# A change to a kernel

A Trainium2 kernel in raw Bass. Each change is traced through the code before it is run; then its result is given, and at the end why.

## The inputs

From the reference program:

~~~python
kernel_name = 'mk_macaron_d1_jaxref_r8_7475c8'
~~~

The reference program's inputs, by name, type and shape:

~~~text
L0_attn_x: float32 [2, 512, 256]
L0_attn_Wq: float32 [256, 128]
L0_attn_Wk: float32 [256, 128]
L0_attn_Wkg1: float32 [256, 16]
L0_attn_Wkg2: float32 [16, 128]
L0_attn_bkg2: float32 [128]
L0_attn_Wv: float32 [256, 256]
L0_attn_Wg: float32 [256, 256]
L0_attn_bg: float32 [256]
L0_attn_Wo: float32 [256, 256]
L0_attn_ln1_w: float32 [256]
L0_attn_ln2_w: float32 [256]
L0_attn_W1: float32 [256, 704]
L0_attn_W3: float32 [256, 704]
L0_attn_W2: float32 [704, 256]
L0_ffn_weight: float32 [256, 256]
L0_ffn_bias: float32 [256]
~~~

## The kernel

This version passes the check below. Parts that the changes do not touch are left out, as marked.

~~~python
from collections import Counter
from contextlib import ExitStack
import numpy as np
import concourse.bass as bass
from concourse import mybir
F32 = mybir.dt.float32
BF16 = mybir.dt.bfloat16
F16 = mybir.dt.float16
ALU = mybir.AluOpType
ACT = mybir.ActivationFunctionType
AX = mybir.AxisListType
P = 128
B, L, D = 2, 512, 256
KC = D // P
H = 16
KD = D // 2 // H
HD = D // H
RANK = 16
HID = 704
FULL = HID // P
LAST = HID - FULL * P
OCT = P // H
QMAX = 127.0
OFFSET = 1536.0
ROUND = 12582912.0 + 0x6600
EPS = 1e-5
NORMALIZER = 16.0
KSCALE = float(D // H) ** -0.5
TABLES = {"exp": "natural_log_exp_and_others", "silu": "silu_and_others"}
TILES = B * L // P
UNITS = [(0, 0, 1), (0, 1, 1), (0, 2, 2), (1, 0, 2), (1, 2, 1), (1, 3, 1)]
NU = len(UNITS)
WIDEST = P * max(count for _, _, count in UNITS)
def whole(block):
    return block.bitcast(F16).rearrange("p (n two) -> p n two", two=2)[:, :, 0]
def batch(u):
    return UNITS[u][0]
def count(u):
    return UNITS[u][2]
def width(u):
    return P * UNITS[u][2]
def first_tile(u):
    b, first, _ = UNITS[u]
    return b * (L // P) + first
def tiles_of(u):
    return first_tile(u), first_tile(u) + count(u)
def tiles(u):
    return slice(*tiles_of(u))
def tokens(u):
    return slice(P * first_tile(u), P * first_tile(u) + width(u))
def own(u):
    _, first, _ = UNITS[u]
    return slice(P * first, P * first + width(u))
ORDER = (0, 2, 4, 6, 1, 3, 5, 7)
GROUP = 4
NG = HD // GROUP
JOINED = [(1024 if u else 512) // width(u) for u in range(NU)]
SCANS = [HD // n for n in JOINED]
CONTINUED = [u for u in range(NU) if UNITS[u][1]]
SHARED = {5: 0}
BIG = 4000.0
PAIRS = 3
def stages(text):
    return [tuple(int(w) if w.isdigit() else w for w in stage.split()) for stage in text.split(",")]
STAGES = {
    "sync": stages(
        "x 0, x 1, x 2, wload kg, x 3, wload wv, x 4, wload wkq, x 5, wload wgo, wload w13, wload w2, load 0 0, "
        "load 0 2, load 0 4, load 0 6, load 0 1, load 0 3, load 0 5, load 0 7, load 1 0, load 1 2, load 1 4, load "
        "1 6, load 1 1, load 1 3, load 1 5, load 1 7, load 2 0, load 2 2, load 2 4, load 2 6, load 2 1, load 2 3, "
        "load 2 5, load 2 7, load 3 0, load 3 2, load 3 4, load 3 6, load 3 1, load 3 3, load 3 5, load 3 7, load "
        "4 0, load 4 2, load 4 4, load 4 6, load 4 1, load 4 3, load 4 5, load 4 7, load 5 0, load 5 2, load 5 4, "
        "load 5 6, load 5 1, load 5 3, load 5 5, load 5 7, store 0, store 1, store 2, store 3, store 4, store 5"),
    "gpsimd": stages(
        "bias, xb 0, xb 1, xb 2, xb 3, xs 1 0, nbz, wvc, xs 1 1, xs 1 2, nm 0, xb 4, xs 1 3, xs 1 4, nm 1, decay "
        "0, xb 5, kv 0 0, kv 0 2, kv 0 4, kv 0 6, xs 1 5, kv 0 1, nrs 3, kv 0 3, kv 0 5, nm 2, nm 3, decay 1, kv "
        "0 7, nrs 4, kv 1 0, kv 1 2, kv 1 4, kv 1 6, kv 1 1, kv 1 3, kv 1 5, kv 1 7, nm 4, decay 2, kv 2 0, kv 2 "
        "2, kv 2 4, kv 2 6, mrs 0, nrs 5, kv 2 1, kv 2 3, nm 5, skip 0, kv 2 5, kv 2 7, kv 3 0, kv 3 2, decay 3, "
        "kv 3 4, mrs 1, kv 3 6, kv 3 1, kv 3 3, kv 3 5, kv 3 7, kv 4 0, mrs 2, kv 4 2, kv 4 4, kv 4 6, kv 4 1, kv "
        "4 3, kv 4 5, kv 4 7, decay 4, kv 5 0, kv 5 2, kv 5 4, skip 1, skip 2, kv 5 6, kv 5 1, decay 5, kv 5 3, "
        "kv 5 5, kv 5 7, x2b 0, mrs 3, mrs 4, x2b 1, x2b 2, skip 3, mrs 5, skip 4, skip 5, xs 2 0, xs 2 1, xs 2 "
        "2, x2b 3, x2b 4, xs 2 3, x2b 5, xs 2 4, xs 2 5"),
    "vector": stages(
        "consts, stats 1 0, stats 1 1, wmax, wround, wqT, amax 1 0, amax 1 1, stats 1 2, stats 1 3, vsum, ffn 1 "
        "0, stats 1 4, moments 0, amax 1 2, norm1 0, amax 1 3, ffn 1 1, stats 1 5, moments 1, ffn 1 2, amax 1 4, "
        "norm1 1, moments 2, ffn 1 3, norm1 2, amax 1 5, ffn 1 4, moments 3, scan 0 0, moments 4, scan 0 1, qs 0 "
        "0, qs 0 1, scan 0 2, scan 0 3, qs 0 2, qs 0 3, ffn 1 5, carry 1 0, og 0, scan 1 0, on 0, qs 1 0, carry 1 "
        "1, res 0, scan 1 1, qs 1 1, moments 5, carry 2 0, og 1, scan 2 0, on 1, scan 2 1, res 1, qs 2 0, qs 2 1, "
        "carry 2 1, hid 0 0, hid 0 1, scan 2 2, hid 0 2, scan 2 3, qs 2 2, qs 2 3, x2 0, scan 3 0, stats 2 0, og "
        "2, on 2, qs 3 0, hid 1 0, res 2, scan 3 1, hid 1 1, scan 3 2, qs 3 1, hid 1 2, scan 3 3, qs 3 2, qs 3 3, "
        "carry 4 0, x2 1, hid 2 0, carry 4 1, scan 4 0, og 3, hid 2 1, on 3, hid 2 2, scan 4 1, res 3, carry 5 0, "
        "carry 5 1, qs 4 0, qs 4 1, stats 2 1, scan 5 0, og 4, x2 2, amax 2 0, on 4, stats 2 2, qs 5 0, res 4, "
        "hid 3 0, scan 5 1, hid 3 1, qs 5 1, hid 3 2, amax 2 1, amax 2 2, og 5, on 5, x2 3, res 5, hid 4 0, hid 4 "
        "1, hid 4 2, stats 2 3, x2 4, hid 5 0, hid 5 1, stats 2 4, ffn 2 0, hid 5 2, amax 2 3, amax 2 4, ffn 2 1, "
        "x2 5, stats 2 5, ffn 2 2, amax 2 5, ffn 2 3, ffn 2 4, ffn 2 5"),
    "scalar": stages(
        "cen 1 0, cen 1 1, wround, wdiag, round 1 0, round 1 1, wqT, hws, xqT 1 0, xqT 1 1, cen 1 2, cen 1 3, cen "
        "1 4, gw, nrs 0, round 1 2, xnT 1 0, xqT 1 2, v 0, round 1 3, nrs 1, z 0, xqT 1 3, round 1 4, k 0, xnT 1 "
        "1, cen 1 5, xqT 1 4, nrs 2, k 1, z 1, v 1, a 0, xnT 1 2, table silu, g 0, g 1, g 2, round 1 5, xin 0, "
        "norm1 3, v 2, xqT 1 5, xnT 1 3, table exp, a 1, osq 0, z 2, xin 1, rstd 0, k 2, norm1 4, xin 2, xnT 1 4, "
        "k 3, z 3, sq 0, v 3, a 2, v 4, osq 1, k 4, norm2 0, z 4, rstd 1, table silu, g 3, norm1 5, xnT 2 0, g 4, "
        "silu 0 0, xnT 1 5, sq 1, xin 3, silu 0 1, silu 0 2, xin 4, table exp, a 3, v 5, k 5, norm2 1, z 5, osq "
        "2, xnT 2 1, rstd 2, table silu, silu 1 0, silu 1 1, sq 2, norm2 2, g 5, xnT 2 2, silu 1 2, silu 2 0, "
        "table exp, a 4, osq 3, table silu, silu 2 1, table exp, rstd 3, table silu, silu 2 2, table exp, a 5, "
        "cen 2 0, sq 3, norm2 3, osq 4, xin 5, xnT 2 3, cen 2 1, rstd 4, table silu, silu 3 0, sq 4, cen 2 2, "
        "norm2 4, silu 3 1, silu 3 2, osq 5, xnT 2 4, round 2 0, round 2 1, table exp, rstd 5, sq 5, table silu, "
        "silu 4 0, round 2 2, norm2 5, silu 4 1, silu 4 2, xnT 2 5, cen 2 3, xqT 2 0, xqT 2 1, silu 5 0, silu 5 "
        "1, silu 5 2, cen 2 4, round 2 3, xqT 2 2, round 2 4, cen 2 5, xqT 2 3, xqT 2 4, round 2 5, xqT 2 5"),
    "tensor": stages(
        "warm0 14, wquant, wscale, xqT 1 0, xqT 1 1, ffn 1 0, warm 5, gatew, warm 5, xnT 1 0, ffn 1 1, xqT 1 2, v "
        "0, ffn 1 2, kz 0, xqT 1 3, warm 8, xnT 1 1, ffn 1 3, q 0, xqT 1 4, kz 1, ffn 1 4, v 1, xnT 1 2, g 0, g "
        "1, g 2, v 2, xqT 1 5, xnT 1 3, kz 2, ffn 1 5, sum 0 0, sum 0 1, q 1, var 0, kz 3, wo 0, xnT 1 4, v 3, "
        "sum 1 0, v 4, kz 4, sum 1 1, q 2, g 3, var 1, xnT 2 0, wo 1, g 4, xnT 1 5, up 0 0, up 0 1, up 0 2, v 5, "
        "kz 5, down 0 0, down 0 1, down 0 2, sum 2 0, sum 2 1, q 3, xnT 2 1, var 2, up 1 0, wo 2, up 1 1, g 5, "
        "down 1 0, down 1 1, xnT 2 2, up 1 2, up 2 0, down 1 2, sum 3 0, sum 3 1, q 4, up 2 1, var 3, up 2 2, wo "
        "3, down 2 0, down 2 1, sum 4 0, sum 4 1, q 5, xnT 2 3, down 2 2, var 4, up 3 0, wo 4, up 3 1, up 3 2, "
        "sum 5 0, sum 5 1, xnT 2 4, down 3 0, var 5, down 3 1, down 3 2, wo 5, up 4 0, up 4 1, up 4 2, xnT 2 5, "
        "down 4 0, down 4 1, xqT 2 0, xqT 2 1, down 4 2, up 5 0, up 5 1, ffn 2 0, up 5 2, down 5 0, xqT 2 2, ffn "
        "2 1, down 5 1, down 5 2, ffn 2 2, xqT 2 3, xqT 2 4, ffn 2 3, ffn 2 4, xqT 2 5, ffn 2 5"),
}
ROTATING = (4, 5, 6, 7)
Q_BANK, O_BANK = 2, 3
PARTS = [min(NG, SCANS[u]) for u in range(NU)]
def keys_of(s):
    if s[0] in ("sum", "q", "warm", "warm0"):
        return []
    if s[0] == "wquant":
        return [("wqT", k) for k in range(KC)]
    if s[0] == "wscale":
        return [("ws",)]
    if s[0] == "up":
        return [("upa", *s[1:]), ("upb", *s[1:])]
    if s[0] == "down":
        return [("x2", s[1])]
    return [s]
def bank_plan():
    plan, fills, last, n = {}, {}, {}, 0
    used = {number: i - len(ROTATING) for i, number in enumerate(ROTATING)}
    left = Counter(key for s in STAGES["tensor"] for key in keys_of(s))
    held = set()
    for at, s in enumerate(STAGES["tensor"]):
        def idle():
            return min((number for number in ROTATING if number not in held), key=used.get)
        if s[0] == "warm":
            plan[("warm", at)] = (idle(), 0, last.get(idle()))
        for key in keys_of(s):
            n += 1
# ... lines 147 to 157 left out
PLAN = bank_plan()
def macaron_block(nc, x, w_ffn, small, gate, w_v, w_kq, w_go, w_up, w_down, out):
    ctx = ExitStack()
    with ctx:
        def sb(name, shape, dt=F32):
            return ctx.enter_context(nc.sbuf_tensor(name, shape, dt))
        def sem(name):
            return ctx.enter_context(nc.semaphore(name))
        x_in = sb("x_in", [P, TILES, D])
        x1 = sb("x1", [P, TILES, D])
        xin = sb("xin", [P, TILES, D])
        cen = sb("cen", [P, TILES, D])
        xqT = sb("xqT", [P, KC, B * L], BF16)
        xT = sb("xT", [P, KC, B * L])
        k_sb = sb("k_sb", [P, B * L])
        v_sb = sb("v_sb", [P, 2 * B * L])
        lg = sb("lg", [P, 2, WIDEST])
        rl = sb("rl", [P, 2, WIDEST])
        gs = sb("gs", [P, 2 * B * L])
        gl = sb("gl", [P, 2, WIDEST])
        gl_first = sb("gl_first", [P, 2])
        first = sb("first", [P, 2])
        kv = sb("kv", [P, sum(HD * width(u) for u in range(NU) if u not in SHARED)])
        qs = sb("qs", [P, 2, OCT * WIDEST])
        osq = sb("osq", [P, 2, 2 * WIDEST])
        og = sb("og", [P, 2, 2 * WIDEST])
        sil = sb("sil", [P, 2, 2 * WIDEST])
        hid = sb("hid", [P, 2, FULL * WIDEST])
        hid_last = sb("hid_last", [P, 2, WIDEST])
        wv = sb("wv", [P, KC, D])
        wkq = sb("wkq", [P, 2, KC, P])
        wgo = sb("wgo", [P, 4, D])
        gw = sb("gw", [P, KC, P])
        wup = sb("wup", [P, KC, 2 * HID])
        w2 = sb("w2", [P, FULL + 1, D])
# ... lines 193 to 210 left out
        stats = sb("stats", [P, TILES, 6])
        mv = sb("mv", [P, 3, TILES, 2])
        var = sb("var", [P, 2, TILES])
        amax = sb("amax", [P, 2, TILES])
        xs = sb("xs", [P, 2, TILES])
        inv = sb("inv", [P, 2, TILES])
        nvar = sb("nvar", [P, 2, TILES])
        nrs = sb("nrs", [P, 2, TILES])
        nm = sb("nm", [P, 2, TILES])
        ssum = sb("ssum", [P, TILES])
        mrs = sb("mrs", [P, TILES])
        decay = ctx.enter_context(nc.psum_tensor("bank_decay", [P, 1024], F32))
        bank = [None, None] + [ctx.enter_context(nc.psum_tensor(f"bank{i}", [P, 512], F32)) for i in range(2, 8)]
# ... lines 224 to 234 left out
        pool_step = sem("pool_step")
# ... lines 236 to 268 left out
        first_ready = sem("first_ready")
        xin_ready = sem("xin_ready")
        g_ready = sem("g_ready")
        kv_ready = sem("kv_ready")
        scanned = sem("scanned")
        carried = sem("carried")
        qs_ready = sem("qs_ready")
# ... lines 276 to 318 left out
        def to_fill(key):
            number, _, former = PLAN[key]
            if former:
                nc.tensor.wait_ge(*emptied_by(former))
                if former[0] == "kz":
                    nc.tensor.wait_ge(rl_ready, former[1] + 1)
            return bank[number], filled[number]
        def complete(eng, key):
            number, fills, _ = PLAN[key]
            eng.wait_ge(filled[number], fills)
            return bank[number]
        def rows_of(a, u):
            b, first, count = UNITS[u]
            return a[b, first * P:(first + count) * P, :].rearrange("(i p) c -> p i c", p=P)
        def all_of(a, u):
            return a[:, tiles(u), :].rearrange("p i c -> p (i c)")
        def gated(u):
            return gs[:, 2 * tokens(u).start:2 * tokens(u).stop]
        def segments(u):
            base = sum(HD * width(v) for v in range(SHARED.get(u, u)))
            return kv[:, base:base + HD * width(u)].rearrange("p (s n) -> p s n", n=width(u))
        def values(u):
            return v_sb[:, 2 * tokens(u).start:2 * tokens(u).stop]
        def nth_pair(u, c):
            return OCT * u + ORDER.index(c) + 1
        def pair(c):
            at = 2 * ORDER.index(c)
            return slice(at, at + 2)
        def quads(g):
            return slice(GROUP * g, GROUP * g + GROUP)
        def products(u, par):
            return qs[:, par, 0:OCT * width(u)].rearrange("p (s n) -> p s n", n=width(u))
        def scans_before(u):
            return sum(SCANS[:u])
        def halves_before(u):
            return 2 * sum(v < u for v in CONTINUED)
        def queries(u):
            return bank[Q_BANK][:, 0:width(u)]
        w_gate, w_out = wgo[:, 0:2, :], wgo[:, 2:4, :]
        wk, wq = wkq[:, 0, :, :], wkq[:, 1, :, :]
        w1, w3, wl = wup[:, :, 0:FULL * P], wup[:, :, FULL * P:2 * FULL * P], wup[:, :, 2 * FULL * P:2 * HID]
        bz, lnw = smalls[:, 0:1], smalls[:, 1:5].rearrange("p (i k) -> p i k", i=2)
        bgc, half_bias = smalls[:, 5:7], smalls[:, 7:7 + D]
        block = ctx.enter_context(nc.Block())
        @block.sync
        def _(sync):
            for s in STAGES["sync"]:
                if s[0] == "x":
                    u = s[1]
                    sync.dma_start(x_in[:, tiles(u), :], rows_of(x, u)).then_inc(x_loaded[u], 16)
# ... lines 369 to 382 left out
                elif s[0] == "load":
                    _, u, c = s
                    sync.wait_ge(v_ready, u + 1)
                    if u in SHARED and c == ORDER[0]:
                        former = SHARED[u]
                        sync.wait_ge(qs_ready, NG * (former + 1))
                        sync.wait_ge(carried, halves_before(former + 2))
                    if u >= 2:
                        sync.wait_ge(kv_ready, nth_pair(u - 2, c))
                    n = 2 * width(u)
                    src = values(u)[c::OCT, :]
# ... lines 394 to 401 left out
        def _(pool):
# ... lines 403 to 418 left out
            steps = 0
            def step():
                nonlocal steps
                steps += 1
                return steps
            for s in STAGES["gpsimd"]:
# ... lines 425 to 428 left out
                elif s[0] == "nbz":
                    pool.wait_ge(small_loaded, 16)
                    pool.tensor_scalar(nbz[:, :], bz[:, :], -1.0, 0.0, ALU.mult, ALU.add).then_inc(nbz_ready, 1)
                elif s[0] == "wvc":
                    pool.wait_ge(vsum_ready, 1)
# ... lines 434 to 446 left out
                elif s[0] == "xs":
                    _, st, u = s
                    pool.wait_ge(moments_ready[st], u + 1)
                    pool.tensor_scalar(var[:, st - 1, tiles(u)], mv[:, 2 * st - 2, tiles(u), 1], 1.0, EPS, ALU.mult, ALU.add
                                       ).then_inc(pool_step, 1)
                    pool.wait_ge(pool_step, step())
                    pool.tensor_tensor(var[:, st - 1, tiles(u)], var[:, st - 1, tiles(u)], half_exp[:, 0, 0:count(u)], ALU.pow
                                       ).then_inc(pool_step, 1)
                    pool.wait_ge(pool_step, step())
                    pool.wait_ge(amax_ready[st], u + 1)
                    pool.tensor_tensor(xs[:, st - 1, tiles(u)], amax[:, st - 1, tiles(u)], var[:, st - 1, tiles(u)], ALU.mult
                                       ).then_inc(pool_step, 1)
                    pool.wait_ge(pool_step, step())
                    pool.tensor_scalar(xs[:, st - 1, tiles(u)], xs[:, st - 1, tiles(u)], 1.0 / QMAX, 1e-12, ALU.mult, ALU.max
                                       ).then_inc(xs_ready[st], 1)
                elif s[0] == "nrs":
                    u = s[1]
                    pool.wait_ge(nvar_ready, u + 1)
                    pool.tensor_tensor(nrs[:, :, tiles(u)], nvar[:, :, tiles(u)], half_exp[:, :, 0:count(u)], ALU.pow
                                       ).then_inc(nrs_ready[u], 1)
                elif s[0] == "nm":
                    u = s[1]
                    pool.wait_ge(nrs_ready[u], 1)
                    for r in range(2):
                        ins = pool.tensor_tensor(nm[:, r, tiles(u)], mv[:, 1, tiles(u), 0], nrs[:, r, tiles(u)], ALU.mult)
                    ins.then_inc(pool_step, 1)
                    pool.wait_ge(pool_step, step())
                    pool.tensor_scalar(nm[:, :, tiles(u)], nm[:, :, tiles(u)], -1.0, 0.0, ALU.mult, ALU.add
                                       ).then_inc(nm_ready, 1)
                elif s[0] == "kv":
                    _, u, c = s
                    T = width(u)
                    pool.wait_ge(k_ready, u + 1)
                    pool.wait_ge(v_spread[u % 2][c], 16 * (u // 2 + 1))
                    both = segments(u)[:, pair(c), :]
                    pool.tensor_tensor(both, both, k_sb[:, tokens(u)].unsqueeze(1).broadcast_to([P, 2, T]), ALU.mult
                                       ).then_inc(kv_ready, 1)
                elif s[0] == "decay":
                    u = s[1]
                    T = width(u)
                    pool.wait_ge(rl_ready, u + 1)
                    pool.wait_ge(ln_ready, u + 1)
                    if u >= 2:
                        pool.wait_ge(a_ready, u - 1)
                    pool.tensor_tensor(gl_first[:, u % 2:u % 2 + 1], lg[:, u % 2, 0:1], rl[:, u % 2, 0:1], ALU.add)
                    pool.tensor_tensor(gl[:, u % 2, 1:T], lg[:, u % 2, 1:T], rl[:, u % 2, 1:T], ALU.add
                                       ).then_inc(gl_ready, 1)
                elif s[0] == "mrs":
                    u = s[1]
                    pool.wait_ge(ssum_ready, u + 1)
                    pool.tensor_scalar(mrs[:, tiles(u)], ssum[:, tiles(u)], 1.0 / D, EPS, ALU.mult, ALU.add
                                       ).then_inc(pool_step, 1)
                    pool.wait_ge(pool_step, step())
                    pool.tensor_tensor(mrs[:, tiles(u)], mrs[:, tiles(u)], half_exp[:, 0, 0:count(u)], ALU.pow).then_inc(mrs_ready, 1)
                elif s[0] == "skip":
                    u = s[1]
                    pool.wait_ge(res_ready, u + 1)
                    pool.tensor_tensor(x1[:, tiles(u), :], x1[:, tiles(u), :], xin[:, tiles(u), :], ALU.add
                                       ).then_inc(skip_ready, 1)
                elif s[0] == "x2b":
                    u = s[1]
                    pool.wait_ge(x2_ready, u + 1)
# ... lines 509 to 513 left out
        def _(act):
# ... lines 515 to 518 left out
            steps = 0
            def step():
                nonlocal steps
                steps += 1
                return steps
            for s in STAGES["scalar"]:
# ... lines 525 to 560 left out
                elif s[0] == "xqT":
                    _, st, u = s
                    T = width(u)
# ... lines 564 to 566 left out
                elif s[0] == "nrs":
                    u = s[1]
                    act.wait_ge(nvar_ready, u + 1)
                    act.activation(nrs[:, :, tiles(u)], nvar[:, :, tiles(u)], ACT.Ln).then_inc(scalar_step, 1)
                    act.wait_ge(scalar_step, step())
                    act.activation(nrs[:, :, tiles(u)], nrs[:, :, tiles(u)], ACT.Exp, scale=-0.5).then_inc(nrs_ready[u], 1)
                elif s[0] == "norm1":
                    u = s[1]
# ... lines 575 to 579 left out
                elif s[0] == "xnT":
                    _, st, u = s
                    T = width(u)
# ... lines 583 to 589 left out
                elif s[0] == "z":
                    u = s[1]
                    T = width(u)
# ... lines 593 to 604 left out
                elif s[0] == "a":
                    u = s[1]
                    T = width(u)
                    act.wait_ge(gl_ready, u + 1)
                    if u in CONTINUED:
                        if u - 2 in CONTINUED:
                            act.wait_ge(carried, halves_before(u - 1))
                        act.activation(first[:, u % 2:u % 2 + 1], gl_first[:, u % 2:u % 2 + 1], ACT.Exp,
                                       scale=-1.0 / NORMALIZER).then_inc(first_ready, 1)
                    if u:
                        act.wait_ge(scanned, scans_before(u))
                    decays = decay[:, 0:JOINED[u] * T].rearrange("p (s n) -> p s n", n=T)
                    act.activation(decays, gl[:, u % 2, 0:T].unsqueeze(1).broadcast_to([P, JOINED[u], T]), ACT.Exp,
                                   scale=-1.0 / NORMALIZER).then_inc(a_ready, 1)
                elif s[0] == "v":
                    u = s[1]
                    T = width(u)
                    pb = complete(act, s)
                    act.activation(values(u), pb[:, 0:2 * T], ACT.Copy).then_inc(v_ready, 1)
                elif s[0] == "k":
                    u = s[1]
                    T = width(u)
# ... lines 627 to 635 left out
                elif s[0] == "g":
                    u = s[1]
                    T = width(u)
# ... lines 639 to 643 left out
                elif s[0] == "osq":
                    u = s[1]
                    T = width(u)
                    act.wait_ge(summed, 2 * (u + 1))
                    if u >= 2:
                        complete(act, ("var", u - 2))
                    act.activation(osq[:, u % 2, 0:2 * T], bank[O_BANK][:, 0:2 * T], ACT.Square).then_inc(osq_ready, 1)
                elif s[0] == "rstd":
                    u = s[1]
                    T = width(u)
# ... lines 654 to 663 left out
                elif s[0] == "mrs":
                    u = s[1]
                    act.wait_ge(ssum_ready, u + 1)
                    act.activation(mrs[:, tiles(u)], ssum[:, tiles(u)], ACT.Ln, scale=1.0 / D, bias=epsc[:, :]
                                   ).then_inc(scalar_step, 1)
                    act.wait_ge(scalar_step, step())
                    act.activation(mrs[:, tiles(u)], mrs[:, tiles(u)], ACT.Exp, scale=-0.5).then_inc(mrs_ready, 1)
                elif s[0] == "norm2":
                    u = s[1]
# ... lines 673 to 676 left out
                elif s[0] == "silu":
                    _, u, n = s
                    T = width(u)
# ... lines 680 to 690 left out
        def _(pe):
            def project(dst, weights, u):
                for k in range(KC):
                    mm = pe.matmul(dst, weights[k], xT[:, k, tokens(u)], start=(k == 0), stop=(k == KC - 1))
                return mm
            for at, s in enumerate(STAGES["tensor"]):
# ... lines 697 to 728 left out
                elif s[0] in ("xqT", "xnT"):
                    kind, st, u = s
                    T = width(u)
# ... lines 732 to 745 left out
                elif s[0] == "ffn":
# ... lines 747 to 752 left out
                    for i in range(count(u)):
                        rows = slice(tokens(u).start + i * P, tokens(u).start + i * P + P)
                        for k in range(KC):
                            mm = pe.matmul(pb[:, i * D:i * D + D], xqT[:, k, rows], wqT[:, k, :],
                                           start=(k == 0), stop=(k == KC - 1))
                    mm.then_inc(full, 1)
                elif s[0] == "kz":
                    u = s[1]
                    T = width(u)
# ... lines 762 to 767 left out
                elif s[0] == "v":
                    u = s[1]
                    T = width(u)
                    pe.wait_ge(wv_ready, 2)
                    pe.wait_ge(xT_ready[1], u + 1)
                    pb, full = to_fill(s)
                    for t in range(2):
                        mm = project(pb[:, t * T:t * T + T], [wv[:, k, t * P:t * P + P] for k in range(KC)], u)
                    mm.then_inc(full, 1)
                elif s[0] == "q":
                    u = s[1]
                    T = width(u)
                    pe.wait_ge(xT_ready[1], u + 1)
                    pe.wait_ge(loaded["wkq"], 16)
                    if u:
                        pe.wait_ge(qs_ready, NG * u)
                    project(queries(u), [wq[:, k, :] for k in range(KC)], u).then_inc(q_ready, 1)
                elif s[0] == "g":
                    u = s[1]
                    T = width(u)
                    pe.wait_ge(loaded["wgo"], 16)
                    pe.wait_ge(xT_ready[1], u + 1)
                    pb, full = to_fill(s)
                    for t in range(2):
                        mm = project(pb[:, t * T:t * T + T], [w_gate[:, k, t * P:t * P + P] for k in range(KC)], u)
                    mm.then_inc(full, 1)
                elif s[0] == "sum":
                    _, u, par = s
                    T = width(u)
                    if u == 0 and par == 0:
                        pe.wait_ge(matrices_ready, 3)
                    if u and par == 0:
                        pe.wait_ge(og_ready, u)
                    pe.wait_ge(qs_ready, NG * u + 2 * (par + 1))
                    for i in range(GROUP):
                        mm = pe.matmul(bank[O_BANK][32 * i:32 * i + 32, 0:2 * T], pick[:, par, :],
                                       products(u, par)[:, 2 * i:2 * i + 2, :].rearrange("p t n -> p (t n)"),
                                       start=(par == 0), stop=(par == 1), tile_position=(0, 32 * i))
                    mm.then_inc(summed, 1)
                elif s[0] == "var":
                    u = s[1]
                    T = width(u)
# ... lines 810 to 815 left out
                elif s[0] == "wo":
                    u = s[1]
                    T = width(u)
# ... lines 819 to 826 left out
                elif s[0] == "up":
                    _, u, n = s
                    T = width(u)
# ... lines 830 to 840 left out
                elif s[0] == "down":
                    _, u, n = s
                    T = width(u)
# ... lines 844 to 862 left out
        def _(dve):
            steps = 0
            def step():
                nonlocal steps
                steps += 1
                return steps
            def moments(src, which, u, done):
                for i in range(*tiles_of(u)):
                    ins = dve.bn_stats(stats[:, i, :], src[:, i, :])
                ins.then_inc(vector_step, 1)
                dve.wait_ge(vector_step, step())
                for i in range(*tiles_of(u)):
                    ins = dve.bn_aggr(mv[:, which, i, :], stats[:, i, :])
                ins.then_inc(done, 1)
            for s in STAGES["vector"]:
                if s[0] == "consts":
                    dve.memset(zeros[:, :], 0.0).then_inc(zeros_ready, 1)
                    dve.wait_ge(const_step, 6)
                    dve.tensor_reduce(headmean[:, 0:H], ident[:, :].rearrange("p (m h) -> p h m", h=H), AX.X, ALU.add
                                      ).then_inc(vector_step, 1)
                    dve.wait_ge(vector_step, step())
                    dve.tensor_scalar(headmean[:, H:P].rearrange("p (m h) -> p m h", h=H),
                                      headmean[:, 0:H].unsqueeze(1).broadcast_to([P, OCT - 1, H]), 1.0 / HD, None,
                                      ALU.mult).then_inc(vector_step, 1)
                    dve.wait_ge(vector_step, step())
                    dve.tensor_copy(headmean[:, 0:H], headmean[:, H:2 * H]).then_inc(matrices_ready, 1)
                    for par in range(2):
# ... lines 890 to 892 left out
                elif s[0] == "wmax":
                    dve.wait_ge(w_loaded, 16)
                    dve.tensor_reduce(wst[:, 0:2], w_in[:, :, :], AX.X, ALU.max, apply_absolute_value=True
                                      ).then_inc(vector_step, 1)
                    dve.wait_ge(vector_step, step())
                    dve.tensor_scalar(wst[:, 2:4], wst[:, 0:2], 1e-8, 1.0 / QMAX, ALU.max, ALU.mult
                                      ).then_inc(vector_step, 1)
                    dve.wait_ge(vector_step, step())
                    dve.reciprocal(wst[:, 4:6], wst[:, 2:4]).then_inc(wscale_ready, 1)
                elif s[0] == "wround":
# ... lines 903 to 905 left out
                elif s[0] == "wqT":
                    pb = complete(dve, ("wqT", 1))
                    dve.tensor_scalar(wqT[:, 1, :], pb[:, 0:D], -OFFSET, None, ALU.add).then_inc(wqT_ready[1], 1)
                elif s[0] == "vsum":
                    dve.wait_ge(loaded["wv"], 16)
# ... lines 911 to 913 left out
                    ins.then_inc(vector_step, 1)
                    dve.wait_ge(vector_step, step())
                    dve.tensor_scalar(vsum[:, :], vsum[:, :], -1.0 / HD, None, ALU.mult).then_inc(vsum_ready, 1)
                elif s[0] == "stats":
                    _, st, u = s
# ... lines 919 to 931 left out
                elif s[0] == "xqT":
                    _, st, u = s
                    T = width(u)
                    pb = complete(dve, s)
                    dve.tensor_scalar(xqT[:, :, tokens(u)], pb[:, 0:KC * T].rearrange("p (k n) -> p k n", k=KC),
                                      -OFFSET, None, ALU.add).then_inc(xqT_ready[st], 1)
                elif s[0] == "xnT":
                    _, st, u = s
                    T = width(u)
# ... lines 941 to 947 left out
                elif s[0] == "v":
                    u = s[1]
                    T = width(u)
                    pb = complete(dve, s)
                    dve.tensor_copy(values(u), pb[:, 0:2 * T]).then_inc(v_ready, 1)
                elif s[0] == "amax":
# ... lines 954 to 957 left out
                    dve.wait_ge(amax_ready[st], u + 1)
                    dve.reciprocal(inv[:, st - 1, tiles(u)], amax[:, st - 1, tiles(u)]).then_inc(vector_step, 1)
                    dve.wait_ge(vector_step, step())
                    dve.tensor_scalar(inv[:, st - 1, tiles(u)], inv[:, st - 1, tiles(u)], -QMAX, -EPS ** -0.5 * 1e12,
                                      ALU.mult, ALU.max).then_inc(inv_ready[st], 1)
                elif s[0] == "round":
                    _, st, u = s
# ... lines 965 to 969 left out
                elif s[0] == "ffn":
# ... lines 971 to 975 left out
                    for i in range(count(u)):
                        tile = first_tile(u) + i
                        ins = dve.scalar_tensor_tensor(out=pb[:, i * D:i * D + D], in0=pb[:, i * D:i * D + D],
                                                       scalar=xs[:, st - 1, tile:tile + 1], in1=half_ws[:, :],
                                                       op0=ALU.mult, op1=ALU.mult)
                    ins.then_inc(vector_step, 1)
                    dve.wait_ge(vector_step, step())
                    if st == 1:
                        dve.wait_ge(xb_ready, u + 1)
                        base, dst = x1, x1
                    else:
                        dve.wait_ge(x2b_ready, u + 1)
                        base, dst = xin, x_in
                    dve.tensor_tensor(all_of(dst, u), all_of(base, u), pb[:, 0:count(u) * D], ALU.add
                                      ).then_inc(ffn_done[st], 1)
                elif s[0] == "moments":
                    u = s[1]
                    dve.wait_ge(ffn_done[1], u + 1)
                    moments(x1, 1, u, vector_step)
                    dve.wait_ge(vector_step, step())
                    dve.tensor_scalar(nvar[:, 0, tiles(u)], mv[:, 1, tiles(u), 1], EPS, None, ALU.add)
                    dve.tensor_scalar(nvar[:, 1, tiles(u)], mv[:, 1, tiles(u), 1], 1.0 + EPS, EPS * EPS,
                                      ALU.mult, ALU.add).then_inc(nvar_ready, 1)
                elif s[0] == "norm1":
                    u = s[1]
                    dve.wait_ge(nrs_ready[u], 1)
                    for i in range(*tiles_of(u)):
                        ins = dve.tensor_scalar(cen[:, i, :], x1[:, i, :], mv[:, 1, i, 0:1],
                                                nrs[:, 1, i:i + 1], ALU.subtract, ALU.mult)
                    ins.then_inc(xn_ready[1][u], 1)
                elif s[0] == "carry":
                    _, u, half = s
                    cols = slice(half * HD // 2, (half + 1) * HD // 2)
                    dve.wait_ge(first_ready, CONTINUED.index(u) + 1)
                    dve.wait_ge(kv_ready, OCT * u + OCT // 2 * (half + 1))
                    dve.wait_ge(scanned, scans_before(u - 1) + SCANS[u - 1] // 2 * (half + 1))
                    dve.scalar_tensor_tensor(out=segments(u)[:, cols, 0], in0=segments(u - 1)[:, cols, width(u - 1) - 1],
                                             scalar=first[:, u % 2:u % 2 + 1], in1=segments(u)[:, cols, 0],
                                             op0=ALU.mult, op1=ALU.add).then_inc(carried, 1)
                elif s[0] == "scan":
                    _, u, g = s
                    n = JOINED[u]
                    dve.wait_ge(a_ready, u + 1)
                    if u in CONTINUED:
                        dve.wait_ge(carried, halves_before(u) + 2 * g // SCANS[u] + 1)
                    else:
                        dve.wait_ge(kv_ready, OCT * u + n // 2 * (g + 1))
                    slot = segments(u)[:, n * g:n * g + n, :].rearrange("p s n -> p (s n)")
                    dve.tensor_tensor_scan(slot, decay[:, 0:n * width(u)], slot, 0.0, ALU.mult, ALU.add
                                           ).then_inc(scanned, 1)
                elif s[0] == "qs":
                    _, u, g = s
                    T = width(u)
                    columns = HD // PARTS[u]
                    par, half = divmod(columns * g, OCT)
                    dve.wait_ge(q_ready, u + 1)
                    dve.wait_ge(scanned, scans_before(u) + -(-SCANS[u] * (g + 1) // PARTS[u]))
                    if u:
                        dve.wait_ge(summed, 2 * u - 1 + par)
                    query = queries(u).unsqueeze(1).broadcast_to([P, columns, T])
                    dve.tensor_tensor(products(u, par)[:, half:half + columns, :],
                                      segments(u)[:, columns * g:columns * g + columns, :], query,
                                      ALU.mult).then_inc(qs_ready, NG // PARTS[u])
                elif s[0] == "og":
                    u = s[1]
                    T = width(u)
# ... lines 1042 to 1047 left out
                elif s[0] == "on":
                    u = s[1]
                    T = width(u)
# ... lines 1051 to 1054 left out
                    rows = og[:, u % 2, 0:2 * T].rearrange("p (t n) -> p t n", t=2)
                    dve.tensor_tensor(rows, rows, rstd, ALU.mult).then_inc(on_ready, 1)
                elif s[0] == "res":
                    u = s[1]
# ... lines 1059 to 1062 left out
                elif s[0] == "hid":
                    _, u, n = s
                    T = width(u)
# ... lines 1066 to 1070 left out
                    if n < PAIRS - 1:
                        dve.tensor_tensor(hid[:, u % 2, 2 * n * T:2 * n * T + 2 * T], sil[:, i % 2, 0:2 * T],
                                          pb[:, 0:2 * T], ALU.mult).then_inc(hid_ready, 1)
                    else:
                        pa = complete(dve, ("upa", u, n))
                        dve.tensor_tensor(hid[:, u % 2, 2 * n * T:2 * n * T + T], sil[:, i % 2, 0:T], pb[:, 0:T], ALU.mult)
                        dve.tensor_tensor(hid_last[LAST:P, u % 2, 0:T], sil[LAST:P, i % 2, T:2 * T],
                                          pa[LAST:P, T:2 * T], ALU.mult).then_inc(hid_ready, 1)
                elif s[0] == "x2":
                    u = s[1]
# ... lines 1081 to 1084 left out
def rows(w):
    return w.reshape(-1, P, w.shape[1]).transpose(1, 0, 2)
def by_column(w):
    return w.reshape(-1, H, HD).transpose(0, 2, 1).reshape(-1, D)
def by_halves(w):
    return w.reshape(-1, H, 2, OCT).transpose(0, 2, 1, 3).reshape(-1, D)
# ... lines 1091 to 1098 left out
    up = [L0_attn_W1[:, :cut], L0_attn_W3[:, :cut], L0_attn_W1[:, cut:], L0_attn_W3[:, cut:]]
    down = np.concatenate([L0_attn_W2[:cut], L0_attn_W2[cut:], L0_attn_W2[cut:]], axis=0)
# ... lines 1101 to 1112 left out
def kernel(**inputs):
    import concourse.bacc as bacc
    from concourse.bass_utils import run_bass_kernel_spmd
    nc = bacc.Bacc("TRN2", target_bir_lowering=False, num_devices=1)
    arrays = laid_out(**{name: np.asarray(a) for name, a in inputs.items()})
    args = [nc.dram_tensor(name, a.shape, mybir.dt.from_np(a.dtype), kind="ExternalInput").ap()
            for name, a in arrays.items()]
    out = nc.dram_tensor("out", (B, L, D), F32, kind="ExternalOutput").ap()
    macaron_block(nc, *args, out)
    r = run_bass_kernel_spmd(nc, [arrays], core_ids=[0])
    return r.results[0]["out"]
~~~

## The check

Each version is built for the chip and then run in the instruction-level simulator with its race detector on. The run must end, and the outputs must be finite and agree with the reference within bounds. A version can fail by a data race, a semaphore race, a deadlock, NaN or inf, wrong values, a read of memory that it has not written, or a refusal by the build. The simulator fills memory that was never written with NaN and refuses most reads of bytes that still belong to an earlier tile.

## Change 1, to the kernel above

~~~diff
--- before.py
+++ after.py
@@ -73,25 +73,25 @@
     "gpsimd": stages(
         "bias, xb 0, xb 1, xb 2, xb 3, xs 1 0, nbz, wvc, xs 1 1, xs 1 2, nm 0, xb 4, xs 1 3, xs 1 4, nm 1, decay "
         "0, xb 5, kv 0 0, kv 0 2, kv 0 4, kv 0 6, xs 1 5, kv 0 1, nrs 3, kv 0 3, kv 0 5, nm 2, nm 3, decay 1, kv "
-        "0 7, nrs 4, kv 1 0, kv 1 2, kv 1 4, kv 1 6, kv 1 1, kv 1 3, kv 1 5, kv 1 7, nm 4, decay 2, kv 2 0, kv 2 "
-        "2, kv 2 4, kv 2 6, mrs 0, nrs 5, kv 2 1, kv 2 3, nm 5, skip 0, kv 2 5, kv 2 7, kv 3 0, kv 3 2, decay 3, "
-        "kv 3 4, mrs 1, kv 3 6, kv 3 1, kv 3 3, kv 3 5, kv 3 7, kv 4 0, mrs 2, kv 4 2, kv 4 4, kv 4 6, kv 4 1, kv "
-        "4 3, kv 4 5, kv 4 7, decay 4, kv 5 0, kv 5 2, kv 5 4, skip 1, skip 2, kv 5 6, kv 5 1, decay 5, kv 5 3, "
-        "kv 5 5, kv 5 7, x2b 0, mrs 3, mrs 4, x2b 1, x2b 2, skip 3, mrs 5, skip 4, skip 5, xs 2 0, xs 2 1, xs 2 "
-        "2, x2b 3, x2b 4, xs 2 3, x2b 5, xs 2 4, xs 2 5"),
+        "0 7, nrs 4, kv 1 0, kv 1 2, kv 1 4, kv 1 6, kv 1 1, kv 1 3, kv 1 5, kv 1 7, carry 1 0, carry 1 1, nm 4, "
+        "decay 2, kv 2 0, kv 2 2, kv 2 4, kv 2 6, mrs 0, nrs 5, kv 2 1, kv 2 3, nm 5, skip 0, kv 2 5, kv 2 7, "
+        "carry 2 0, carry 2 1, kv 3 0, kv 3 2, decay 3, kv 3 4, mrs 1, kv 3 6, kv 3 1, kv 3 3, kv 3 5, kv 3 7, kv "
+        "4 0, mrs 2, kv 4 2, kv 4 4, kv 4 6, kv 4 1, kv 4 3, kv 4 5, kv 4 7, carry 4 0, carry 4 1, decay 4, kv 5 "
+        "0, kv 5 2, kv 5 4, skip 1, skip 2, kv 5 6, kv 5 1, decay 5, kv 5 3, kv 5 5, kv 5 7, carry 5 0, carry 5 "
+        "1, x2b 0, mrs 3, mrs 4, x2b 1, x2b 2, skip 3, mrs 5, skip 4, skip 5, xs 2 0, xs 2 1, xs 2 2, x2b 3, x2b "
+        "4, xs 2 3, x2b 5, xs 2 4, xs 2 5"),
     "vector": stages(
         "consts, stats 1 0, stats 1 1, wmax, wround, wqT, amax 1 0, amax 1 1, stats 1 2, stats 1 3, vsum, ffn 1 "
         "0, stats 1 4, moments 0, amax 1 2, norm1 0, amax 1 3, ffn 1 1, stats 1 5, moments 1, ffn 1 2, amax 1 4, "
         "norm1 1, moments 2, ffn 1 3, norm1 2, amax 1 5, ffn 1 4, moments 3, scan 0 0, moments 4, scan 0 1, qs 0 "
-        "0, qs 0 1, scan 0 2, scan 0 3, qs 0 2, qs 0 3, ffn 1 5, carry 1 0, og 0, scan 1 0, on 0, qs 1 0, carry 1 "
-        "1, res 0, scan 1 1, qs 1 1, moments 5, carry 2 0, og 1, scan 2 0, on 1, scan 2 1, res 1, qs 2 0, qs 2 1, "
-        "carry 2 1, hid 0 0, hid 0 1, scan 2 2, hid 0 2, scan 2 3, qs 2 2, qs 2 3, x2 0, scan 3 0, stats 2 0, og "
-        "2, on 2, qs 3 0, hid 1 0, res 2, scan 3 1, hid 1 1, scan 3 2, qs 3 1, hid 1 2, scan 3 3, qs 3 2, qs 3 3, "
-        "carry 4 0, x2 1, hid 2 0, carry 4 1, scan 4 0, og 3, hid 2 1, on 3, hid 2 2, scan 4 1, res 3, carry 5 0, "
-        "carry 5 1, qs 4 0, qs 4 1, stats 2 1, scan 5 0, og 4, x2 2, amax 2 0, on 4, stats 2 2, qs 5 0, res 4, "
-        "hid 3 0, scan 5 1, hid 3 1, qs 5 1, hid 3 2, amax 2 1, amax 2 2, og 5, on 5, x2 3, res 5, hid 4 0, hid 4 "
-        "1, hid 4 2, stats 2 3, x2 4, hid 5 0, hid 5 1, stats 2 4, ffn 2 0, hid 5 2, amax 2 3, amax 2 4, ffn 2 1, "
-        "x2 5, stats 2 5, ffn 2 2, amax 2 5, ffn 2 3, ffn 2 4, ffn 2 5"),
+        "0, qs 0 1, scan 0 2, scan 0 3, qs 0 2, qs 0 3, ffn 1 5, og 0, scan 1 0, on 0, qs 1 0, res 0, scan 1 1, "
+        "qs 1 1, moments 5, og 1, scan 2 0, on 1, scan 2 1, res 1, qs 2 0, qs 2 1, hid 0 0, hid 0 1, scan 2 2, "
+        "hid 0 2, scan 2 3, qs 2 2, qs 2 3, x2 0, scan 3 0, stats 2 0, og 2, on 2, qs 3 0, hid 1 0, res 2, scan 3 "
+        "1, hid 1 1, scan 3 2, qs 3 1, hid 1 2, scan 3 3, qs 3 2, qs 3 3, x2 1, hid 2 0, scan 4 0, og 3, hid 2 1, "
+        "on 3, hid 2 2, scan 4 1, res 3, qs 4 0, qs 4 1, stats 2 1, scan 5 0, og 4, x2 2, amax 2 0, on 4, stats 2 "
+        "2, qs 5 0, res 4, hid 3 0, scan 5 1, hid 3 1, qs 5 1, hid 3 2, amax 2 1, amax 2 2, og 5, on 5, x2 3, res "
+        "5, hid 4 0, hid 4 1, hid 4 2, stats 2 3, x2 4, hid 5 0, hid 5 1, stats 2 4, ffn 2 0, hid 5 2, amax 2 3, "
+        "amax 2 4, ffn 2 1, x2 5, stats 2 5, ffn 2 2, amax 2 5, ffn 2 3, ffn 2 4, ffn 2 5"),
     "scalar": stages(
         "cen 1 0, cen 1 1, wround, wdiag, round 1 0, round 1 1, wqT, hws, xqT 1 0, xqT 1 1, cen 1 2, cen 1 3, cen "
         "1 4, gw, nrs 0, round 1 2, xnT 1 0, xqT 1 2, v 0, round 1 3, nrs 1, z 0, xqT 1 3, round 1 4, k 0, xnT 1 "
@@ -107,18 +107,18 @@
         "1, silu 5 2, cen 2 4, round 2 3, xqT 2 2, round 2 4, cen 2 5, xqT 2 3, xqT 2 4, round 2 5, xqT 2 5"),
     "tensor": stages(
         "warm0 14, wquant, wscale, xqT 1 0, xqT 1 1, ffn 1 0, warm 5, gatew, warm 5, xnT 1 0, ffn 1 1, xqT 1 2, v "
-        "0, ffn 1 2, kz 0, xqT 1 3, warm 8, xnT 1 1, ffn 1 3, q 0, xqT 1 4, kz 1, ffn 1 4, v 1, xnT 1 2, g 0, g "
-        "1, g 2, v 2, xqT 1 5, xnT 1 3, kz 2, ffn 1 5, sum 0 0, sum 0 1, q 1, var 0, kz 3, wo 0, xnT 1 4, v 3, "
-        "sum 1 0, v 4, kz 4, sum 1 1, q 2, g 3, var 1, xnT 2 0, wo 1, g 4, xnT 1 5, up 0 0, up 0 1, up 0 2, v 5, "
-        "kz 5, down 0 0, down 0 1, down 0 2, sum 2 0, sum 2 1, q 3, xnT 2 1, var 2, up 1 0, wo 2, up 1 1, g 5, "
-        "down 1 0, down 1 1, xnT 2 2, up 1 2, up 2 0, down 1 2, sum 3 0, sum 3 1, q 4, up 2 1, var 3, up 2 2, wo "
-        "3, down 2 0, down 2 1, sum 4 0, sum 4 1, q 5, xnT 2 3, down 2 2, var 4, up 3 0, wo 4, up 3 1, up 3 2, "
-        "sum 5 0, sum 5 1, xnT 2 4, down 3 0, var 5, down 3 1, down 3 2, wo 5, up 4 0, up 4 1, up 4 2, xnT 2 5, "
-        "down 4 0, down 4 1, xqT 2 0, xqT 2 1, down 4 2, up 5 0, up 5 1, ffn 2 0, up 5 2, down 5 0, xqT 2 2, ffn "
-        "2 1, down 5 1, down 5 2, ffn 2 2, xqT 2 3, xqT 2 4, ffn 2 3, ffn 2 4, xqT 2 5, ffn 2 5"),
+        "0, ffn 1 2, kz 0, xqT 1 3, warm 8, xnT 1 1, ffn 1 3, q 0, xqT 1 4, kz 1, q 1, ffn 1 4, v 1, xnT 1 2, g "
+        "0, g 1, g 2, v 2, xqT 1 5, xnT 1 3, kz 2, ffn 1 5, sum 0 0, sum 0 1, q 2, var 0, kz 3, wo 0, xnT 1 4, v "
+        "3, sum 1 0, v 4, kz 4, sum 1 1, g 3, var 1, q 3, xnT 2 0, wo 1, g 4, xnT 1 5, up 0 0, up 0 1, up 0 2, v "
+        "5, kz 5, down 0 0, down 0 1, down 0 2, sum 2 0, sum 2 1, q 4, xnT 2 1, var 2, up 1 0, wo 2, up 1 1, g 5, "
+        "down 1 0, down 1 1, xnT 2 2, up 1 2, up 2 0, down 1 2, sum 3 0, sum 3 1, up 2 1, var 3, up 2 2, wo 3, q "
+        "5, down 2 0, down 2 1, sum 4 0, sum 4 1, xnT 2 3, down 2 2, var 4, up 3 0, wo 4, up 3 1, up 3 2, sum 5 "
+        "0, sum 5 1, xnT 2 4, down 3 0, var 5, down 3 1, down 3 2, wo 5, up 4 0, up 4 1, up 4 2, xnT 2 5, down 4 "
+        "0, down 4 1, xqT 2 0, xqT 2 1, down 4 2, up 5 0, up 5 1, ffn 2 0, up 5 2, down 5 0, xqT 2 2, ffn 2 1, "
+        "down 5 1, down 5 2, ffn 2 2, xqT 2 3, xqT 2 4, ffn 2 3, ffn 2 4, xqT 2 5, ffn 2 5"),
 }
-ROTATING = (4, 5, 6, 7)
-Q_BANK, O_BANK = 2, 3
+ROTATING = (5, 6, 7)
+Q_BANKS, O_BANK = (2, 4), 3
 PARTS = [min(NG, SCANS[u]) for u in range(NU)]
 def keys_of(s):
     if s[0] in ("sum", "q", "warm", "warm0"):
@@ -177,6 +177,7 @@
         gl = sb("gl", [P, 2, WIDEST])
         gl_first = sb("gl_first", [P, 2])
         first = sb("first", [P, 2])
+        brought = sb("brought", [P, 2, HD])
         kv = sb("kv", [P, sum(HD * width(u) for u in range(NU) if u not in SHARED)])
         qs = sb("qs", [P, 2, OCT * WIDEST])
         osq = sb("osq", [P, 2, 2 * WIDEST])
@@ -353,7 +354,7 @@
         def halves_before(u):
             return 2 * sum(v < u for v in CONTINUED)
         def queries(u):
-            return bank[Q_BANK][:, 0:width(u)]
+            return bank[Q_BANKS[u % 2]][:, 0:width(u)]
         w_gate, w_out = wgo[:, 0:2, :], wgo[:, 2:4, :]
         wk, wq = wkq[:, 0, :, :], wkq[:, 1, :, :]
         w1, w3, wl = wup[:, :, 0:FULL * P], wup[:, :, FULL * P:2 * FULL * P], wup[:, :, 2 * FULL * P:2 * HID]
@@ -481,6 +482,17 @@
                     both = segments(u)[:, pair(c), :]
                     pool.tensor_tensor(both, both, k_sb[:, tokens(u)].unsqueeze(1).broadcast_to([P, 2, T]), ALU.mult
                                        ).then_inc(kv_ready, 1)
+                elif s[0] == "carry":
+                    _, u, half = s
+                    cols = slice(half * HD // 2, (half + 1) * HD // 2)
+                    pool.wait_ge(first_ready, CONTINUED.index(u) + 1)
+                    pool.wait_ge(kv_ready, OCT * u + OCT // 2 * (half + 1))
+                    pool.wait_ge(scanned, scans_before(u - 1) + SCANS[u - 1] // 2 * (half + 1))
+                    pool.tensor_scalar(brought[:, u % 2, cols], segments(u - 1)[:, cols, width(u - 1) - 1],
+                                       first[:, u % 2:u % 2 + 1], 0.0, ALU.mult, ALU.add).then_inc(pool_step, 1)
+                    pool.wait_ge(pool_step, step())
+                    pool.tensor_tensor(segments(u)[:, cols, 0], segments(u)[:, cols, 0], brought[:, u % 2, cols], ALU.add
+                                       ).then_inc(carried, 1)
                 elif s[0] == "decay":
                     u = s[1]
                     T = width(u)
@@ -779,8 +791,8 @@
                     T = width(u)
                     pe.wait_ge(xT_ready[1], u + 1)
                     pe.wait_ge(loaded["wkq"], 16)
-                    if u:
-                        pe.wait_ge(qs_ready, NG * u)
+                    if u >= 2:
+                        pe.wait_ge(qs_ready, NG * (u - 1))
                     project(queries(u), [wq[:, k, :] for k in range(KC)], u).then_inc(q_ready, 1)
                 elif s[0] == "g":
                     u = s[1]
@@ -1003,15 +1015,6 @@
                         ins = dve.tensor_scalar(cen[:, i, :], x1[:, i, :], mv[:, 1, i, 0:1],
                                                 nrs[:, 1, i:i + 1], ALU.subtract, ALU.mult)
                     ins.then_inc(xn_ready[1][u], 1)
-                elif s[0] == "carry":
-                    _, u, half = s
-                    cols = slice(half * HD // 2, (half + 1) * HD // 2)
-                    dve.wait_ge(first_ready, CONTINUED.index(u) + 1)
-                    dve.wait_ge(kv_ready, OCT * u + OCT // 2 * (half + 1))
-                    dve.wait_ge(scanned, scans_before(u - 1) + SCANS[u - 1] // 2 * (half + 1))
-                    dve.scalar_tensor_tensor(out=segments(u)[:, cols, 0], in0=segments(u - 1)[:, cols, width(u - 1) - 1],
-                                             scalar=first[:, u % 2:u % 2 + 1], in1=segments(u)[:, cols, 0],
-                                             op0=ALU.mult, op1=ALU.add).then_inc(carried, 1)
                 elif s[0] == "scan":
                     _, u, g = s
                     n = JOINED[u]
~~~

### Trace

**Step 1. The hunks in order.**
- gpsimd list: eight `carry` stages are added, `carry 1`, `2`, `4` and `5`, two halves each. Semaphores touched: `first_ready`, `kv_ready`, `scanned`, `pool_step`, `carried`.
- vector list: the same eight stages leave.
- tensor list: each `q` from `q 1` on moves earlier.
- Constants: `ROTATING` drops bank 4, and `Q_BANKS` is (2, 4).
- New SBUF buffer `brought`, [128, 2, 16] F32.
- `queries(u)` picks the bank by `u % 2`.
- New pool branch `carry`: a `tensor_scalar` into `brought`, then a `tensor_tensor` into column 0 of `segments(u)`.
- `q`: the wait becomes `qs_ready >= NG * (u - 1)` from u = 2.
- The vector `carry` branch goes, with its waits on `first_ready`, `kv_ready` and `scanned`.

**Step 2. Numbers.** `UNITS` gives widths 128, 128, 256, 256, 128, 128. HD is 16 and NG is 4. `JOINED` is 4, 8, 4, 4, 8, 8, so `SCANS` is 4, 2, 4, 4, 2, 2. `CONTINUED` is [1, 2, 4, 5]. `scans_before` runs 0, 4, 6, 10, 14, 16.

**Step 3. Operands of the new pool code.** `brought`, `first` and `segments` are all SBUF. The Trainium skill's PSUM page forbids GpSimd any PSUM access, and neither instruction has a PSUM operand. `first[:, u % 2:u % 2 + 1]` is a [P, 1] scalar, one value per partition. `brought` grows a partition by 2·16·4 = 128 bytes, which is small. Its first write is the `tensor_scalar`, over exactly the `cols` that the `tensor_tensor` reads, and `pool.wait_ge(pool_step, step())` stands between them. The value is last·first + 0.0, then added to column 0, which is the old formula in two instructions.

**Step 4. Is `brought` or `first` overwritten too early?** Slot 0 is used by units 2 and 4, slot 1 by 1 and 5. `carry 4` waits for `first_ready` 3, which `a 4` raises after `act.wait_ge(carried, halves_before(u - 1))`, that is `carried >= 4`. By then both halves of units 1 and 2 have finished. `a 5` follows that wait on the same activation queue, so slot 1 is covered too. That wait closes the reuse, provided the instructions are reached.

**Step 5. Does the scan still see the carried column?** The vector `scan` waits `carried >= halves_before(u) + 2 * g // SCANS[u] + 1`. Unit 1: 1, then 2. Unit 2: 3, 3, 4, 4. Unit 5: 7, 8. Each `carry` half waits `kv_ready >= OCT * u + 4 * (half + 1)`, and four pairs in `ORDER` are the eight segments of `cols`. So `carried` implies that the products are in place, and the removed vector waits are carried over by that chain. `load 5`, which reuses unit 0's range, waits `carried >= 2`; the pool read of `segments(0)` precedes that increment through the `pool_step` wait.

**Step 6. Query banks.** Units 0, 2, 4 use bank 2, and 1, 3, 5 use bank 4. `q 2` overwrites bank 2 after `qs_ready >= 4`, all of unit 0's products. `q 3` waits 8, unit 1's. `q 5` waits 16, unit 3's. The last reader of each bank is therefore done. The positions also allow these waits: `q 2` follows `sum 0 1` (which needs 4), `q 3` follows `sum 1 1` (8), `q 4` follows `sum 2 1` (12), and `q 5` follows `sum 3 1` (16). None of them waits for more than an earlier `sum` on the queue already had. Whether three rotating banks suffice is decided in `bank_plan`, partly left out.

**Step 7. Does the pool reach every `carry`?** The pool queue now holds waits on work that may depend on later pool stages, so each is traced back through its producers.

`carry 1 0` waits `first_ready >= 1`, `kv_ready >= 12`, `scanned >= 2`. `first_ready` 1 comes from `a 1`, which waits `gl_ready >= 2`. The pool raises that in `decay 1`, before `kv 0 7`, so earlier in the list. `scanned` 2 and 4 come from unit 0's scans, which need `a 0` and `kv 0`, both fed by earlier pool stages. The vector stages before `scan 0 3` include `ffn 1 4`, fed by `xb 4`, also earlier. This one proceeds.

`carry 2 0` waits `first_ready >= 2` from `a 2`, which waits `gl_ready >= 3` from `decay 2`. In the new list `decay 2` comes right after `nm 4`, ahead of `kv 2 0`, hence ahead of `carry 2 0`. Its `scanned` values are 5 and 6, from unit 1's scans, which wait `carried` 1 and 2, already given. No cycle shows here.

**Step 8. `carry 4 0`.** The list reads "4 3, kv 4 5, kv 4 7, carry 4 0, carry 4 1, decay 4, kv 5 0". The first wait is `pool.wait_ge(first_ready, CONTINUED.index(u) + 1)`, with `CONTINUED.index(4)` = 2, so 3 is needed. The increments of `first_ready` are in the `a` branch for continued units: `a 1` gives 1, `a 2` gives 2, `a 4` gives 3; `a 3` gives none.

`a 4` begins with `act.wait_ge(gl_ready, u + 1)`, so `gl_ready >= 5`. The increment is in the pool's `decay` branch, one per stage: `decay 0` to `decay 3` make 4, and the fifth is `decay 4`. That stage stands after `carry 4 1` on the same queue.

Could another engine run it? No other list names a `decay` stage. Could the pool pass the wait? The wait is an instruction of the pool's own stream, and everything behind it is held. So the pool waits for `a 4`, and `a 4` waits for `decay 4` behind the pool's wait. The cycle is closed on every schedule.

In the former arrangement the vector engine held that wait, and the pool was free to go on to `decay 4`.

**Step 9. The last one.** `carry 5 0` needs `first_ready` 4 from `a 5`, hence `decay 5`, which stands between `kv 5 1` and `kv 5 3`, ahead of it. Only unit 4 has the two in the wrong order.

**Step 10. Weighing.** Steps 3 to 6 leave the data flow, slot reuse and query banks consistent in the printed lines. The bank planner is partly unseen and carries a little doubt. The certain fault is the cycle of step 8: pool at `carry 4 0`, activation at `a 4`, `gl_ready` resting at 4 and `first_ready` at 2. Nothing found would stop the run sooner, so it is expected never to end, with units 4 and 5 unfinished.

Verdict before the run: it deadlocks (chance of passing: 2 in 100).

### Result

The version deadlocked.

~~~text
DeadlockException: Deadlock detected!
simulate(): machine quiescent with 38 timeline(s) still parked — deadlock:
  Core 0: PL waits for ACT, ACT waits for PL.
  Core 0: PL is stuck at I-522 (EventSemaphore, just before kernel.py:491): first_ready (Sem199) is 2 and must be >= 3. ACT I-953 (Activation, kernel.py:624) would add 1, but comes 1 instruction after I-952, where ACT is stuck; 1 more instruction would add to it.
  Core 0: A
~~~

## Trying a fix

Step 8 found it. PL parks in `carry 4 0` with `first_ready` at 2 of 3; ACT's stuck I-952 is the `gl_ready` wait of `a 4`, one instruction before I-953, which would raise it. The repair must put `decay 4` ahead of `carry 4 0`.

~~~diff
--- before.py
+++ after.py
@@ -77,5 +77,5 @@
         "decay 2, kv 2 0, kv 2 2, kv 2 4, kv 2 6, mrs 0, nrs 5, kv 2 1, kv 2 3, nm 5, skip 0, kv 2 5, kv 2 7, "
         "carry 2 0, carry 2 1, kv 3 0, kv 3 2, decay 3, kv 3 4, mrs 1, kv 3 6, kv 3 1, kv 3 3, kv 3 5, kv 3 7, kv "
-        "4 0, mrs 2, kv 4 2, kv 4 4, kv 4 6, kv 4 1, kv 4 3, kv 4 5, kv 4 7, carry 4 0, carry 4 1, decay 4, kv 5 "
+        "4 0, mrs 2, kv 4 2, kv 4 4, kv 4 6, kv 4 1, kv 4 3, kv 4 5, kv 4 7, decay 4, carry 4 0, carry 4 1, kv 5 "
         "0, kv 5 2, kv 5 4, skip 1, skip 2, kv 5 6, kv 5 1, decay 5, kv 5 3, kv 5 5, kv 5 7, carry 5 0, carry 5 "
         "1, x2b 0, mrs 3, mrs 4, x2b 1, x2b 2, skip 3, mrs 5, skip 4, skip 5, xs 2 0, xs 2 1, xs 2 2, x2b 3, x2b "
~~~

`decay 4` now raises `gl_ready` to 5 before the pool waits, so `a 4` can give `first_ready` 3. Its own wait, `a_ready >= 3`, is met by `a 2`; `z 4`, likely the source of the rest, precedes `a 4`. `carry 4 1` needs `scanned` 14 from `scan 3 3`, ahead of `x2 1`, which likely waits for the held-back `skip 1`. No buffer or count changes. Three rotating banks, planned partly out of sight, are the main remaining risk, and a small one. Chance of passing: 88 in 100.

The patched version passed the check.

The run confirms the forecast: the patched version passes, in the simulator and not on a chip, so moving `decay 4` alone cures the deadlock. The change stays whole: `carry 4 0` depends on `decay 4` through `a 4` anyway. The list shows no other place to mend. Naming `z 4` for the remaining waits, and `skip 1` for `x2 1`, were guesses at left-out lines. The pass does not test each hunk alone.

## Why change 1 failed

The rule that decides comes from the code: a stage behind an unmet wait in one engine's stream is not reached, so it cannot supply what that wait needs.

A chip would hang too: the cycle is in the program's own waits, and the Trainium skill's hang guide lists unsatisfiable semaphore waits as a cause.

The trace in hindsight. The verdict was right, and step 8 decided it.

Step 10's "with units 4 and 5 unfinished" is incomplete: every `x2b` stage stands behind `carry 4 0` on Pool, and each `ffn 2` waits for `x2b_ready`, so none of the six units finishes.

Step 6 left the three rotating banks to `bank_plan`, whose lines are partly left out. The patched version keeps `ROTATING = (5, 6, 7)`, `brought`, the two query banks and all eight carries on Pool, and passes, so in the simulator no second fault showed there.

To carry over. When a stage with waits moves to another engine's in-order list, trace each wait to its producer and check that none needs a stage standing later in that same list; do it for every unit, since here only unit 4 had `carry` ahead of `decay`.
